# A change to a kernel

A Trainium2 kernel in Tile. Each change is traced through the code before it is run; then its result is given, and at the end why.

## The kernel

This version passes the check below. Parts that the changes do not touch are left out, as marked.

~~~python
import math
from contextlib import ExitStack, nullcontext
import concourse.bass as bass
import concourse.tile as tile
from concourse import mybir
from concourse.masks import make_identity
from concourse._compat import with_exitstack
F32 = mybir.dt.float32
BF16 = mybir.dt.bfloat16
I32 = mybir.dt.int32
AF = mybir.ActivationFunctionType
ALU = mybir.AluOpType
AX = mybir.AxisListType
PSUM = bass.MemoryType.PSUM
DRAM = bass.MemoryType.DRAM
P = 128
# ... lines 17 to 21 left out
WC = 512
DI = 512
NG = DI // P
DS = 16
# ... lines 26 to 38 left out
def gnn_kernel(ctx: ExitStack, tc: tile.TileContext, n: int, a: dict, out: bass.AP):
# ... lines 40 to 42 left out
    consts = ctx.enter_context(tc.tile_pool(name="consts", bufs=1))
    keep = ctx.enter_context(tc.tile_pool(name="keep", bufs=1))
    small = ctx.enter_context(tc.tile_pool(name="small", bufs=4))
# ... lines 46 to 53 left out
    def load(pool, name):
        t = pool.tile(list(a[name].shape), F32, name=name)
# ... lines 56 to 62 left out
    def rstd_of(dst, var):
        std = small.tile([P, var.shape[1]], F32, name="std")
        nc.scalar.activation(std, var, AF.Sqrt, bias=eps_t)
# ... lines 66 to 70 left out
    def standardize(dst, y, mean, rstd):
        nc.vector.tensor_scalar(dst, y, mean, rstd, op0=ALU.subtract, op1=ALU.mult)
# ... lines 73 to 78 left out
    def transposed(pool, psum, src, name):
        pt = psum.tile([P, D // P, P], F32, name="ps")
# ... lines 81 to 83 left out
        nc.scalar.copy(t, pt)
        return t
    def aggregate(atp, psum, it, rhs, cols, jh=JH, source=None):
# ... lines 87 to 91 left out
            at = atp.tile([P, jh, P], F32, name="at")
# ... lines 93 to 97 left out
    def attend(pool, psum, w, rhs):
        acc = psum.tile([P, D], F32, name="acc")
        for j0 in range(0, nt, 4):
            m = min(4, nt - j0)
            pt = psum.tile([P, 4, P], F32, name="ps")
# ... lines 103 to 105 left out
            nc.scalar.copy(wt[:, :m, :], pt[:, :m, :])
# ... lines 107 to 111 left out
    def projections(wpool, psum):
# ... lines 113 to 116 left out
        for k in range(2):
            pt = psum.tile([DA, P], F32, name="ps")
            nc.tensor.transpose(pt, w1[:, k, :], ident)
            wt = wpool.tile([DA, P], F32, name=f"w1t{k}")
            nc.scalar.copy(wt, pt)
            pw = psum.tile([P, DA], F32, name="ps")
            nc.tensor.matmul(pw, wt, w2, start=True, stop=True)
            for h in range(2):
                nc.scalar.copy(wkq[h][:, k, (1 - h) * DA:(2 - h) * DA], pw)
    with tc.tile_pool(name="l1b", bufs=1) as wpool, tc.tile_pool(name="l1at", bufs=2) as l1at:
        X0 = F[:, :, :D]
        with tc.tile_pool(name="l0", bufs=1) as pool, tc.tile_pool(name="l0w", bufs=2) as work, \
                tc.tile_pool(name="l0at", bufs=4) as atp, \
                tc.tile_pool(name="l0p", bufs=2, space=PSUM) as psum:
            xa = pool.tile([P, nt, D + 1], F32, name="xa")
            nc.vector.memset(xa[:, :, D:], 1.0)
            for it in range(nt):
                if it:
                    acc = aggregate(atp, psum, it, xa, D + 1)
                else:
                    acc = aggregate(atp, psum, it, xa, D + 1, J0, a["x"])
                    w0 = load(pool, "w0")
                xt = work.tile([P, D // P, P], F32, name="xt")
                nc.sync.dma_start(xt, a["xT"][:, :, it * P:(it + 1) * P])
                deg = small.tile([P, 1], F32, name="deg")
                nc.vector.tensor_scalar_add(deg, acc[:, D:D + 1], 1.0)
                nc.vector.reciprocal(rdeg[:, it:it + 1], deg)
                m = work.tile([P, D], F32, name="m")
                nc.vector.tensor_scalar_mul(m, acc[:, :D], rdeg[:, it:it + 1])
                mt = transposed(work, psum, m, "mt")
                po = psum.tile([P, D], F32, name="po")
                for k in range(4):
                    nc.tensor.matmul(po, xt[:, k, :] if k < 2 else mt[:, k - 2, :], w0[:, k, :],
                                     start=(k == 0), stop=(k == 3))
                y = work.tile([P, D], F32, name="y")
                nc.vector.tensor_add(y, po, xa[:, it, :D])
                layernorm(X0[:, it, :], y)
                if it == nt // 2:
                    projections(pool, psum)
# ... lines 156 to 162 stand in the diff
                return tmp.tile([P, NG, 3 + WC], F32, name="t")
            gw = load(wpool, "gcn_w")
            w_dt = wpool.tile([32 * (NG - 1) + DTR, P + D + P], F32, name="w_dt")
            gb, one = w_dt[0:1, P:P + D], w_dt[0:1, P + D:]
            nc.sync.dma_start(gb, bass.AP(tensor=a["gcn_b"].tensor, offset=a["gcn_b"].offset, ap=[[0, 1], [1, D]]))
            nc.vector.memset(one, 1.0)
            def by_channel(name):
                t = wpool.tile([P, D // P], F32, name=name)
                nc.sync.dma_start(t, bass.AP(tensor=a[name].tensor, offset=a[name].offset, ap=[[1, P], [P, D // P]]))
                return t
            g1, b1 = by_channel("ln1_g"), by_channel("ln1_b")
            w_in, conv_w, conv_b, b_dt, d_skip, w_out, A = (
                load(wpool, x) for x in ("w_in", "conv_w", "conv_b", "b_dt", "D_skip", "w_out", "A_log"))
            nc.scalar.activation(A, A, AF.Exp)
            nc.vector.tensor_scalar_mul(A, A, -1.0)
            carry = wpool.tile([P, DS, NG], F32, name="carry")
            nc.vector.memset(carry, 0.0)
            last = wpool.tile([P, NG, 3], F32, name="last")
            nc.vector.memset(last, 0.0)
            w_sp = wpool.tile([P, NG, 32 * (NG - 1) + DTR], F32, name="w_sp")
            nc.vector.memset(w_sp, 0.0)
            for g in range(NG):
                nc.sync.dma_start(w_dt[32 * g:32 * g + DTR, :P], a["w_dt"][:, g * P:(g + 1) * P])
                nc.sync.dma_start(w_sp[:, :, 32 * g:32 * g + DTR], a["w_xp"][:, :, :DTR])
            for k in range(2):
                nc.sync.dma_start(w_sp[:, :, 32 * k + DTR:32 * k + DTR + DS],
                                  a["w_xp"][:, :, DTR + k * DS:DTR + (k + 1) * DS])
            wg = wpool.tile([P, 2, D + 2], F32, name="wg")
            nc.sync.dma_start(wg[:, :, :D], a["gat_w"])
            for k, v in enumerate(("attn_src", "attn_dst")):
                r = scratch()[:, 0, :D]
                nc.sync.dma_start(r, bass.AP(tensor=a[v].tensor, offset=a[v].offset, ap=[[0, P], [1, D]]))
                for i in range(2):
                    scr = scratch()[:, 0, :D]
                    nc.vector.scalar_tensor_tensor(scr, wg[:, i, :D], 1.0, r, op0=ALU.mult, op1=ALU.mult,
                                                   accum_out=wg[:, i, D + k:D + k + 1])
            mhalf = wpool.tile([P, 4], F32, name="mhalf")
            nc.vector.memset(mhalf, -0.5)
            ends = []
            while not ends or ends[-1] < npad:
                prev = ends[-1] if ends else 0
                ends.append(min(npad, prev + min(WC, (len(ends) + 1) * P)))
# ... lines 205 to 210 stand in the diff
            def convolve():
                rest = []
                full = 0
                for it in range(nt):
                    cb = cpsum.tile([P, 2, D], F32, name="cb")
                    acc, tp = cb[:, 0, :], cb[:, 1, :]
                    for j in range(nt):
                        if j % JC == 0:
                            m = min(JC, nt - j)
                            at = l1at.tile([P, JC, P], F32, name="at")
                            nc.sync.dma_start(at[:, :m, :], a["adjT"][it][:, j:j + m, :])
                        nc.tensor.matmul(acc, at[:, j % JC, :], X0[:, j, :], start=(j == 0), stop=(j == nt - 1))
                        if j % JC == JC - 1:
                            if rest:
                                rest.pop(0)()
                            yield full
                    m = cwork.tile([P, D], F32, name="m")
                    nc.scalar.copy(m, acc)
                    if rest:
                        rest.pop(0)()
                    yield full
                    if rest:
                        rest.pop(0)()
                        full += 1
                    for k in range(2):
                        nc.tensor.transpose(tp[:, k * P:(k + 1) * P], m[:, k * P:(k + 1) * P], ident)
                    mt = cwork.tile([P, D], F32, name="m")
                    nc.scalar.copy(mt, tp)
# ... lines 239 to 241 left out
                    h = cwork.tile([P, D], F32, name="hn")
# ... lines 243 to 250 left out
                    def norm(h=h, rs=rs, nb=nb):
                        tc.keep_in_program_order(nc.scalar.activation(h, h, AF.Identity, scale=rs, bias=nb))
                    def turn(it=it, h=h):
                        c = next(x for x in range(nch) if it * P < ends[x])
                        i = it * P - starts[c]
                        if i == 0:
                            hTs[c] = ch.tile([P, D // P, WC], F32, name="hT")
                        pt = psum.tile([P, WC], F32, name="ps")
                        for k in range(2):
                            nc.tensor.transpose(pt[:, k * P:(k + 1) * P], h[:, k * P:(k + 1) * P], ident)
                        for k in range(2):
                            nc.scalar.activation(hTs[c][:, k, i:i + P], pt[:, k * P:(k + 1) * P], AF.Identity,
                                                 scale=g1[:, k:k + 1], bias=b1[:, k:k + 1])
                    rest = [measure, lambda: None, norm, turn]
                    while it == 0 and rest:
                        rest.pop(0)()
# ... lines 267 to 275 left out
            def pump(steps=1, tiles=0):
                nonlocal done
                while steps > 0 or done < min(tiles, nt):
                    t = next(stream, None)
                    if t is None:
                        return values()
                    done, steps = t, steps - 1
            def values():
# ... lines 284 to 288 left out
                pt = psum.tile([P, WC], F32, name="ps")
                for k in range(2):
                    nc.tensor.transpose(pt[:, k * P:(k + 1) * P], X[:, it, k * P:(k + 1) * P], ident)
                xt = cwork.tile([P, D], F32, name="m")
                nc.scalar.copy(xt, pt[:, :D])
                po = psum.tile([P, WC], F32, name="ps")
                for k in range(2):
                    nc.tensor.matmul(po[:, :D + 2], xt[:, k * P:(k + 1) * P], wg[:, k, :], start=(k == 0), stop=(k == 1))
                nc.scalar.copy(col[:, it, :], po[:, D:D + 2])
                g = F[:, it, D:]
                nc.scalar.activation(g, col[:, it, 0:1], AF.Exp, scale=0.2)
                nc.scalar.mul(F[:, it, :D], po[:, :D], g)
            def project(c, g, w):
                ps = psum.tile([P, WC], F32, name="ps")
                for k in range(2):
                    nc.tensor.matmul(ps[:, :w], w_in[:, k, g * P:(g + 1) * P], hTs[c][:, k, :w],
                                     start=(k == 0), stop=(k == 1))
                return ps[:, :w]
            def head(c):
                w = ends[c] - starts[c]
                xc = scratch()
                nc.gpsimd.tensor_copy(xc[:, :, :3], last)
                u = us[c] = ch.tile([P, NG, WC], F32, name="u", bufs=1)[:, :, :w]
                for g in range(NG + 1):
                    if g < NG:
                        nc.scalar.copy(xc[:, g, 3:3 + w], project(c, g, w))
                        nc.scalar.activation(u[:, g, :], xc[:, g, 0:w], AF.Identity, scale=conv_w[:, g, 0:1],
                                             bias=conv_b[:, g:g + 1])
# ... lines 317 to 329 stand in the diff
                                     start=(g == 0), stop=(g == NG - 1))
                left = scratch()[:w_sp.shape[2], 0, :w]
                nc.scalar.copy(left, ps[:w_sp.shape[2], :w])
                bc = rows_of[c] = l1d.tile([2, DS, w], F32, name=f"bc{c}")
                for k in range(2):
                    nc.sync.dma_start(bc[k], left[32 * k + DTR:32 * k + DTR + DS])
                yield None
                v, e = (scratch()[:, :, :w] for _ in range(2))
                for g0 in range(0, NG, 2):
                    pair = [psum.tile([P, WC], F32, name="ps") for _ in range(2)]
                    with tc.high_priority():
                        for g, ps in enumerate(pair, g0):
                            k = slice(32 * g, 32 * g + DTR)
                            nc.tensor.matmul(ps[:, :w], w_dt[k, :P], left[k], start=True, stop=True)
                    for g, ps in enumerate(pair, g0):
# ... lines 345 to 363 stand in the diff
            def gate_input(c, i):
                m = us[c].shape[2] // P
                if i == 0:
                    szs[c] = ch.tile([P, WC // P, DI], F32, name="sz", bufs=1)[:, :m, :]
                ps = psum.tile([P, DI], F32, name="ps")
                for k in range(2):
# ... lines 370 to 410 stand in the diff
                        nc.tensor.matmul(y[:, g * P:(g + 1) * P], h[:, g, i * P:(i + 1) * P], ident, is_transpose=True,
                                         start=(first and g == 0), stop=(last and g == NG - 1))
            def gate(c, ys):
                for i, y in enumerate(ys):
                    nc.vector.tensor_mul(szs[c][:, i, :], y, szs[c][:, i, :])
            def gated(c, i):
                pt = psum.tile([P, NG, P], F32, name="ps")
                for g in range(NG):
                    nc.tensor.transpose(pt[:, g, :], szs[c][:, i, g * P:(g + 1) * P], ident)
                gt = tmp.tile([P, NG, P], F32, name="gt", bufs=1)
                nc.scalar.copy(gt, pt)
                return gt
            def residual(c, i, gt):
                it = starts[c] // P + i
                po = psum.tile([P, WC], F32, name="ps")[:, :D]
                for g in range(NG):
                    nc.tensor.matmul(po, gt[:, g, :], w_out[:, g, :], start=(g == 0), stop=(g == NG - 1))
                nc.vector.tensor_add(X[:, it, :], X0[:, it, :], po)
            def back(c):
                m = szs[c].shape[1]
                mv = small.tile([P, WC // P, 2], F32, name="mvc")
                ahead = gated(c, 0)
                for i in range(m):
                    gt, ahead = ahead, gated(c, i + 1) if i + 1 < m else None
                    residual(c, i, gt)
                    stats(mv[:, i, :], X[:, starts[c] // P + i, :])
                rs = small.tile([P, WC // P], F32, name="rsc")
                power(rs[:, :m], mv[:, :m, 1])
                nb = small.tile([P, WC // P], F32, name="nbc")
                nc.gpsimd.tensor_tensor(nb[:, :m], mv[:, :m, 0], rs[:, :m], op=ALU.mult)
                nc.gpsimd.tensor_scalar(nb[:, :m], nb[:, :m], -1.0, None, op0=ALU.mult)
                yield
                for i in range(m):
                    it = starts[c] // P + i
                    x = nc.scalar.activation(X[:, it, :], X[:, it, :], AF.Identity, scale=rs[:, i:i + 1], bias=nb[:, i:i + 1])
                    if i == 0:
                        tc.keep_in_program_order(x)
                nonlocal ready
# ... lines 449 to 502 stand in the diff
            for i in range(m):
                it = starts[nch - 1] // P + i
                gt, ahead = ahead, gated(nch - 1, i + 1) if i + 1 < m else None
                residual(nch - 1, i, gt)
                mv = small.tile([P, 2], F32, name="mv")
                stats(mv, X[:, it, :])
                rs, nb = (small.tile([P, 1], F32, name=x) for x in ("rs", "nb"))
                power(rs, mv[:, 1:2])
                nc.gpsimd.tensor_scalar(nb, mv[:, 0:1], rs, -1.0, op0=ALU.mult, op1=ALU.mult)
                nc.scalar.activation(X[:, it, :], X[:, it, :], AF.Identity, scale=rs, bias=nb)
                while valued < ready:
                    values()
                ready = it + 1
            while valued < nt:
                values()
    half = nt // 2 * P
    nseg = npad // SEG
    with tc.tile_pool(name="l3", bufs=1) as pool, tc.tile_pool(name="l3d", bufs=1, space=DRAM) as dram:
        kT = [pool.tile([2 * DA, half], F32, name=f"kT{p}") for p in range(2)]
        qd = [dram.tile([nt, 2 * DA, P], F32, name=f"qd{p}") for p in range(2)]
        mhalf = pool.tile([P, 1], F32, name="mhalf")
        nc.vector.memset(mhalf, -0.5)
        def power(rs, mv):
            nc.gpsimd.tensor_scalar(rs, mv[:, 1:2], EPS, None, op0=ALU.add)
            nc.gpsimd.tensor_tensor(rs, rs, mhalf, op=ALU.pow)
        def key_and_query(work, ps, p, it, xt):
            h, j = divmod(it * P, half)
            for k in range(2):
                nc.tensor.matmul(ps, wkq[h][:, k, :], xt[:, k, :], start=(k == 0), stop=(k == 1))
            key, query = (slice(x * DA, (x + 1) * DA) for x in (h, 1 - h))
            nc.scalar.copy(kT[p][key, j:j + P], ps[key, :])
            q = work.tile([2 * DA, P], F32, name="q")
            nc.scalar.copy(q[query, :], ps[query, :])
            for x in (0, DA):
                nc.sync.dma_start(qd[p][it, x:x + DA, :], q[query, :])
        def layer2_any():
            with tc.tile_pool(name="l2", bufs=1) as pool, tc.tile_pool(name="l2w", bufs=2) as work, \
                    tc.tile_pool(name="l2p", bufs=3, space=PSUM) as psum:
# ... lines 541 to 546 left out
                for it in range(nt):
# ... lines 548 to 551 left out
                    nc.scalar.copy(H[:, it, :], po)
                    for k, v in enumerate((asr, ads)):
# ... lines 554 to 556 left out
                for j0 in range(0, nt, 4):
                    m = min(4, nt - j0)
                    pt = psum.tile([P, 4, P], F32, name="ps")
                    for j in range(m):
                        nc.tensor.transpose(pt[:, j, :], col[:, j0 + j, 0:1].to_broadcast([P, P]), ident)
                    nc.scalar.copy(src[:, j0 * P:(j0 + m) * P], pt[:, :m, :].rearrange("p a b -> p (a b)"))
                for it in range(nt):
# ... lines 564 to 569 left out
                    nc.scalar.activation(sn, src[:, :n], AF.Identity, bias=col[:, it, 1:2])
# ... lines 571 to 575 left out
                    nc.scalar.activation(sn, sn, AF.Exp, bias=neg)
# ... lines 577 to 585 left out
                    nc.scalar.activation(ex, ex, AF.Exp)
                    nc.vector.scalar_tensor_tensor(o, o, 0.0, X[:, it, :], op0=ALU.max, op1=ALU.add)
                    nc.vector.scalar_tensor_tensor(X[:, it, :], ex, -1.0, o, op0=ALU.add, op1=ALU.add)
# ... lines 589 to 594 left out
                    key_and_query(work, psum.tile([P, P], F32, name="ps"), 0, it, xt)
        with tc.tile_pool(name="l2c", bufs=1) as cpool:
            fit = cpool.tile([1, 1], I32, name="fit")
            ats = [cpool.tile([P, min(JH, nt - j0), P], F32, name=f"at{j0}") for j0 in range(0, nt, JH)]
            for k, at in enumerate(ats):
                nc.sync.dma_start(at, a["adjT"][0][:, k * JH:k * JH + at.shape[1], :])
            with tc.tile_pool(name="l2a", bufs=1) as wpool, \
                    tc.tile_pool(name="l2p", bufs=3, space=PSUM) as psum:
# ... lines 603 to 606 left out
                pm = psum.tile([2, P], F32, name="ps")
# ... lines 608 to 612 left out
                ps = psum.tile([1, 1], F32, name="ps")
# ... lines 614 to 618 left out
                nc.scalar.activation(q, col[:, :, 0], AF.Exp, scale=0.8)
                eps = cpool.tile([P, nt], F32, name="eps")
                nc.scalar.activation(eps, col[:, :, 1], AF.Exp, scale=-1.0)
                nc.vector.tensor_scalar_mul(eps, eps, 1e-8)
                r = cpool.tile([P, npad], F32, name="r")
                for j0 in range(0, nt, 4):
                    m = min(4, nt - j0)
                    pt = psum.tile([P, 4, P], F32, name="ps")
                    for j in range(m):
                        nc.tensor.transpose(pt[:, j, :], col[:, j0 + j, 1:2].to_broadcast([P, P]), ident)
                    nc.scalar.activation(r[:, j0 * P:(j0 + m) * P], pt[:, :m, :].rearrange("p a b -> p (a b)"),
                                         AF.Exp, scale=-0.8)
            def layer2():
                with tc.tile_pool(name="l2", bufs=1) as pool, tc.tile_pool(name="l2w", bufs=2) as work, \
                        tc.tile_pool(name="l2at", bufs=4) as atp, \
                        tc.tile_pool(name="l2p", bufs=3, space=PSUM) as psum:
                    def project(it):
                        xt = transposed(work, psum, X[:, it, :], "xt")
                        key_and_query(work, psum.tile([P, P], F32, name="ps"), 0, it, xt)
                    for it in range(nt):
                        acc = psum.tile([P, D + 1], F32, name="acc")
                        for j0 in range(0, nt, JH):
                            m = min(JH, nt - j0)
                            if it:
                                at = atp.tile([P, JH, P], F32, name="at")
# ... lines 644 to 647 left out
                            nc.vector.tensor_tensor(
                                w[:, :m, :], r[:, None, it * P:(it + 1) * P].to_broadcast([P, m, P]),
                                q[:, j0:j0 + m, None].to_broadcast([P, m, P]), op=ALU.max)
# ... lines 651 to 662 left out
                        nc.scalar.activation(ex, ex, AF.Exp)
                        o = work.tile([P, D], F32, name="o")
                        nc.scalar.activation(o, acc[:, :D], AF.Relu, scale=den)
                        nc.vector.scalar_tensor_tensor(o, ex, -1.0, o, op0=ALU.add, op1=ALU.add)
# ... lines 667 to 671 left out
                        nc.gpsimd.tensor_scalar(X[:, it, :], o, mv[:, 0:1], rs, op0=ALU.subtract, op1=ALU.mult)
# ... lines 673 to 681 left out
        for k, x in enumerate((-0.5, -1.0, 0.3, 1.5)):
# ... lines 683 to 689 left out
        if npad > n:
            nc.vector.reduce_sum(valid, ident[:, P - (npad - n):], axis=AX.X)
            nc.vector.tensor_scalar(valid, valid, -1.0, 1.0, op0=ALU.mult, op1=ALU.add)
# ... lines 693 to 697 left out
        here = tc.keep_in_program_order
        def in_order(op):
            return lambda *x, **k: tc.keep_in_program_order(op(*x, **k))
        def scores(work, psum, p, q, e):
            copy = in_order(nc.scalar.copy) if p else nc.scalar.copy
# ... lines 703 to 705 left out
            for c0 in range(0, half, KC):
                pl = psum.tile([P, 2, 512], F32, name="sc", bufs=1)
                ws = [min(KC, n - c0 - h * half) for h in range(2)]
                with tc.high_priority() if not p else nullcontext():
                    for h, w in enumerate(ws):
# ... lines 711 to 716 left out
                if ws[0] == ws[1]:
                    copy(halves[:, :, c0:c0 + ws[0]], pl[:, :, :ws[0]])
                else:
                    for h, w in enumerate(ws):
                        copy(halves[:, h, c0:c0 + w], pl[:, h, :w])
                yield
        def aggregated(atp, psum, it, rhs, each=J3):
# ... lines 724 to 726 left out
                at = atp.tile([P, J3, P], F32, name="at")
# ... lines 728 to 734 left out
        def diffused(work, atp, psum, p, it, out, each=J3):
# ... lines 736 to 738 left out
            if p:
                s = work.tile([P, D], F32, name="s")
                nc.sync.dma_start(s, sd[it])
                nc.gpsimd.tensor_tensor(t, t, s, op=ALU.add)
# ... lines 743 to 746 left out
            nc.vector.scalar_tensor_tensor(d, acc, rd, t, op0=ALU.mult, op1=ALU.add)
            out.append(d)
        def attended(work, psum, e, rhs, tp=2, copy=nc.scalar.copy):
            acc = psum.tile([P, D], F32, name="acc")
            for j0 in range(0, nt, 4):
# ... lines 752 to 756 left out
                copy(wt[:, :m, :], pt[:, :m, :])
# ... lines 758 to 762 left out
        def last_of(steps):
            *_, x = steps
# ... lines 765 to 779 left out
        def crossing(work, v, top, base, lim, add=ALU.add, reached=ALU.is_ge):
            k = top.shape[1]
            cs = work.tile([P, k], F32, name="cs", bufs=1)
            nc.vector.tensor_tensor_scan(cs, ones[:, :k], top, initial=base, op0=ALU.mult, op1=add)
# ... lines 784 to 793 left out
        def search_short(work, sm, e, total, v, kept):
# ... lines 795 to 799 left out
            nc.scalar.activation(e, e, AF.Exp, bias=neg, accum_out=total)
            nc.scalar.activation(top, top, AF.Exp, bias=neg)
# ... lines 802 to 806 left out
        def search_long(work, sm, e, total, v, kept, halves=False):
# ... lines 808 to 814 left out
            here(nc.scalar.activation(junk, e, AF.Exp, bias=neg[:, 0:1], scale=0.5, accum_out=root))
            yield
            here(nc.scalar.activation(e, e, AF.Exp, bias=neg[:, 1:2], accum_out=total))
# ... lines 818 to 827 left out
            here(nc.scalar.activation(junk, e, AF.Relu, bias=nc1, accum_out=f1))
            yield
            here(nc.scalar.activation(junk, e, AF.Sign, bias=c1, scale=-1.0, accum_out=sg))
            yield
            nc.vector.tensor_scalar(k1, sg, -0.5, npad / 2, op0=ALU.mult, op1=ALU.add)
            nc.vector.scalar_tensor_tensor(m1, k1, c1, f1, op0=ALU.mult, op1=ALU.add)
            rc, na = t("rc"), t("na")
            nc.vector.reciprocal(rc, c1)
            nc.vector.tensor_scalar(na, m1, lim, rc, op0=ALU.add, op1=ALU.mult)
            den, nu, p, q = t("den"), t("nu"), t("p"), t("q")
            nc.vector.tensor_scalar(den, k1, 0.5, UNDER, op0=ALU.mult, op1=ALU.add)
            nc.vector.reciprocal(den, den)
            nc.vector.tensor_scalar(nu, na, UNDER, den, op0=ALU.add, op1=ALU.mult)
            nc.vector.tensor_scalar(p, nu, 0.0, 1.0, op0=ALU.max, op1=ALU.add)
# ... lines 842 to 848 left out
            nc.gpsimd.tensor_tensor(big, k1, na, op=ALU.subtract)
            nc.gpsimd.tensor_scalar(big, big, 32.0, HUGE, op0=ALU.is_lt, op1=ALU.mult)
            s, dm, ends, same = t("s"), t("dm"), t1(sm, "ends", 2), t("same")
            nc.gpsimd.tensor_tensor(s, c2, c1, op=ALU.subtract)
            nc.gpsimd.tensor_scalar(same, s, 0.0, None, op0=ALU.is_equal)
            nc.gpsimd.tensor_tensor(s, s, same, op=ALU.add)
            nc.gpsimd.tensor_scalar(ends, factors[:, 2:], k1, 1.0, op0=ALU.mult, op1=ALU.max)
            yield
            here(nc.scalar.activation(junk, e, AF.Relu, bias=nc2, accum_out=f2))
            yield
            here(nc.scalar.activation(junk, e, AF.Sign, bias=c2, scale=-1.0, accum_out=sg))
            yield
            nc.vector.tensor_scalar(k2, sg, -0.5, npad / 2, op0=ALU.mult, op1=ALU.add)
            nc.vector.scalar_tensor_tensor(m2, k2, c2, f2, op0=ALU.mult, op1=ALU.add)
# ... lines 863 to 865 left out
            nc.vector.tensor_scalar(s, s, ends[:, 0:1], ends[:, 1:2], op0=ALU.max, op1=ALU.min)
            nc.vector.reciprocal(s, s)
            c3 = t("c3")
            nc.vector.scalar_tensor_tensor(c3, c2, UNDER, m2, op0=ALU.mult, op1=ALU.add)
            nc.vector.tensor_scalar(c3, c3, lim, s, op0=ALU.add, op1=ALU.mult)
            nc.vector.scalar_tensor_tensor(c3, c3, c2, big, op0=ALU.add, op1=ALU.max)
            rest, base = t("rest"), t("base")
            cand = candidates(work)
            for h, r in enumerate((rest, base)):
# ... lines 875 to 882 left out
            nc.gpsimd.tensor_scalar(base, base, rest, total, op0=ALU.add, op1=ALU.subtract)
# ... lines 884 to 886 left out
            cs = crossing(work, v, top, base, lim, ALU.subtract, ALU.is_le)
# ... lines 888 to 893 left out
            nc.vector.tensor_scalar(upper, upper, v, 0.0, op0=ALU.is_equal, op1=ALU.add, accum_out=r[:, :1])
            nc.vector.tensor_sub(r[:, :1], r[:, 1:], r[:, :1])
            drops = sm.tile([P, 2, 8], F32, name="drop")
            nc.vector.tensor_tensor(drops, count[:, None, :].to_broadcast([P, 2, 8]),
                                    r[:, :, None].to_broadcast([P, 2, 8]), op=ALU.is_ge)
            nc.vector.tensor_scalar(drops, drops, -HUGE, v, op0=ALU.mult, op1=ALU.add)
            sums = t1(sm, "sums", 2)
            for i, c in enumerate((0, half)):
                drop = drops[:, i, :]
                part = e[:, c:c + half]
                with tc.issue_after(bound[0].ins):
# ... lines 905 to 919 left out
        def first(work, psum, it, acc, f, xf):
# ... lines 921 to 924 left out
            for i, v in enumerate((xf, xa)):
# ... lines 926 to 932 left out
            for k in range(4):
                mm = nc.tensor.matmul(ps[:, 0, :], xt[:, k, :], (u1 if k < 2 else u2)[:, 0, k % 2, :],
                                      start=(k == 0), stop=(k == 3))
                if k == 0:
                    tc.keep_in_program_order(mm)
# ... lines 938 to 944 left out
            nc.scalar.copy(Y[:, it, :], ps[:, 1, :])
            nc.scalar.copy(G[:, it, :], pg[:, 0, :])
            key_and_query(work, pg[:, 1, :P], 1, it, xt[:, 2:, :])
            yield
        def second(work, psum, it, acc, f, xf):
            h = work.tile([P, D], F32, name="h")
            nc.vector.scalar_tensor_tensor(h, acc, f, xf, op0=ALU.mult, op1=ALU.add)
            xb = work.tile([P, D], F32, name="t")
            nc.gpsimd.tensor_tensor(xb, X[:, it, :], b3, op=ALU.add)
# ... lines 954 to 958 left out
            nc.gpsimd.tensor_scalar(h, h, mv[:, 0:1], rs, op0=ALU.subtract, op1=ALU.mult)
            nc.gpsimd.tensor_tensor(h, h, g3, op=ALU.mult)
            nc.gpsimd.tensor_tensor(h, h, xb, op=ALU.add)
# ... lines 962 to 969 left out
            here(nc.scalar.activation(h, h, AF.Identity, scale=rs, bias=nb))
# ... lines 971 to 973 left out
        def unresolved(sm, psum, p):
# ... lines 975 to 977 left out
            nc.vector.scalar_tensor_tensor(a, tot, -TOP_P, kept, op0=ALU.mult, op1=ALU.add)
            nc.vector.scalar_tensor_tensor(f1, tot, tol, a, op0=ALU.mult, op1=ALU.add)
            nc.vector.tensor_scalar(f1, f1, 0.0, None, op0=ALU.is_ge)
            nc.vector.tensor_sub(a, a, v)
            nc.vector.scalar_tensor_tensor(f2, tot, -tol, a, op0=ALU.mult, op1=ALU.add)
            nc.vector.scalar_tensor_tensor(f1, f2, 0.0, f1, op0=ALU.is_lt, op1=ALU.mult)
            nc.vector.tensor_scalar(f1, f1, -1.0, 1.0, op0=ALU.mult, op1=ALU.add)
# ... lines 985 to 991 left out
        def both(*parts):
            parts = list(parts)
            while parts:
                parts = [x for x in parts if next(x, parts) is not parts]
        with tc.tile_pool(name="l3w", bufs=2) as work, tc.tile_pool(name="l3s", bufs=4) as sm, \
                tc.tile_pool(name="l3at", bufs=3) as atp:
# ... lines 998 to 1004 left out
            with tc.tile_pool(name="l3p", bufs=2, space=PSUM) as psum:
                es, searches, xfs, todo = {}, {}, [], None
                for i in range(-1, nt):
                    parts = []
                    if i + 1 < nt:
                        parts.append(start(0, i + 1, es, searches, search_short))
                    more = range(len(xfs), min(nt, i + DL + 1))
                    for j in more[:1]:
                        parts.append(diffused(work, atp, psum, 0, j, xfs))
                    both(*parts)
                    if todo is not None:
                        next(todo)
                    if i + 1 < nt:
                        next(searches[i + 1])
                    for j in more[1:]:
                        both(diffused(work, atp, psum, 0, j, xfs))
                    if i >= 0:
                        f = normalizer(sm, kepts[0][:, i:i + 1], tots[0][:, i:i + 1])
                        values = attended(work, psum, es[i], X)
                        next(values)
                        if todo is not None:
                            next(todo)
                        todo = first(work, psum, i, last_of(values), f, xfs[i])
                        next(todo)
                both(todo)
                fl0 = unresolved(sm, psum, 0)
            with tc.tile_pool(name="l3q", bufs=3, space=PSUM) as psum:
                es, searches, xfs = {}, {}, []
                result = iter(())
                for i in range(-2, nt + 1):
                    def search(t):
                        if 0 <= t < nt:
                            next(searches[t])
                    values, logits, spread = iter(()), iter(()), iter(())
                    if 0 < i:
                        values = attended(work, psum, es[i - 1], G, 3, in_order(nc.scalar.copy))
# ... lines 1041 to 1044 left out
                    def slot(products, looks, pair=False):
                        if pair:
                            next(logits, None)
                        for _ in range(products * len(more)):
                            next(spread, None)
                        if pair:
                            next(logits, None)
                        next(values, None)
# ... lines 1053 to 1055 left out
                    next(result, None)
# ... lines 1057 to 1059 left out
                    next(logits, None)
                    next(result, None)
                    for _ in range(3 * len(more)):
                        next(spread, None)
                    next(logits, None)
                    search(i + 2)
                    next(values, None)
                    search(i)
                    next(result, None)
                    slot(3, i + 1, True)
                    slot(3, i + 1, True)
                    for _ in result:
# ... lines 1072 to 1081 left out
                    if 0 < i:
                        f = normalizer(sm, kepts[1][:, i - 1:i], tots[1][:, i - 1:i])
                        result = second(work, psum, i - 1, next(values), f, xfs[i - 1])
# ... lines 1085 to 1091 left out
        def top_p(work, sm, pw, e, total):
# ... lines 1093 to 1098 left out
            for step in (8, 4, 2, 1):
# ... lines 1100 to 1102 left out
                nc.vector.scalar_tensor_tensor(c, d, lo, c, op0=ALU.add, op1=ALU.mult)
# ... lines 1104 to 1106 left out
            for k in range(23):
                over()
                nc.vector.tensor_scalar(d, mass, lim, 0.5 if k < 22 else 1.0, op0=ALU.is_ge, op1=ALU.subtract)
                nc.vector.scalar_tensor_tensor(c, d, bits[:, k:k + 1], c, op0=ALU.mult, op1=ALU.add)
# ... lines 1111 to 1114 left out
            nc.vector.tensor_scalar(ties, ties, d, 1.0, op0=ALU.mult, op1=ALU.add)
            nc.vector.tensor_scalar(junk, e, c, None, op0=ALU.is_equal)
            r = work.tile([P, n], F32, name="rank", bufs=1)
            nc.vector.tensor_tensor_scan(r, junk, junk, initial=0.0, op0=ALU.add, op1=ALU.max)
# ... lines 1119 to 1123 left out
        def again(p, it):
            with tc.tile_pool(name="l3w", bufs=2) as work, tc.tile_pool(name="l3s", bufs=1) as sm, \
                    tc.tile_pool(name="l3at", bufs=2) as atp, tc.tile_pool(name="l3p", bufs=2, space=PSUM) as psum:
# ... lines 1127 to 1135 left out
                nc.vector.tensor_scalar(neg, m8[:, 0:1], -1.0, math.log(1.5), op0=ALU.mult, op1=ALU.add)
                nc.scalar.activation(e, e, AF.Exp, bias=neg, accum_out=total)
# ... lines 1138 to 1141 left out
                both((second if p else first)(work, psum, it, acc, f, xfs[0]))
# ... lines 1143 to 1149 left out
def kernel(**inputs):
# ... lines 1151 to 1154 left out
    n = i["x"].shape[0]
    nt = -(-n // P)
    npad = nt * P
    def rows(w):
        return w.reshape(w.shape[0] // P, P, *w.shape[1:]).swapaxes(0, 1)
    x = np.pad(i["x"], ((0, npad - n), (0, 0)))
    adj = np.pad(i["adj"], ((0, npad - n), (0, npad - n)))
    u = {k: np.stack([rows(m.T) for m in i[f"L3_gnn_{k}"]], 1) for k in ("U1", "U2")}
    arrays = {
        "x": rows(x),
        "xT": rows(x.T),
        "adj": adj[:, :n],
        "adjT": adj.reshape(nt, P, nt, P).transpose(0, 3, 2, 1),
        "w0": rows(i["L0_gnn_W"].T),
        "gcn_w": rows(i["L1_gnn_gcn_w"]),
# ... lines 1170 to 1172 left out
        "w_in": rows(i["L1_gnn_w_in"]),
        "conv_w": rows(i["L1_gnn_conv_w"]),
        "conv_b": rows(i["L1_gnn_conv_b"]),
        "w_xp": rows(i["L1_gnn_w_xp"]),
        "w_dt": i["L1_gnn_w_dt"],
        "b_dt": rows(i["L1_gnn_b_dt"]),
        "A_log": rows(i["L1_gnn_A_log"]),
        "D_skip": rows(i["L1_gnn_D_skip"]),
        "w_out": rows(i["L1_gnn_w_out"]),
        "gat_w": rows(i["L2_gnn_W"].T),
        "attn_src": i["L2_gnn_attn_src"],
        "attn_dst": i["L2_gnn_attn_dst"],
        "W1": rows(i["L3_gnn_W1"].T),
        "W2": i["L3_gnn_W2"].T,
        "W3": rows(i["L3_gnn_W3"].T),
# ... lines 1188 to 1194 left out
    aps = {
        k: nc.dram_tensor(f"in_{k}", v.shape, mybir.dt.from_np(v.dtype), kind="ExternalInput").ap()
# ... lines 1197 to 1203 left out
~~~

## The check

Each version is built for the chip and then run in the instruction-level simulator with its race detector on. The run must end, and the outputs must be finite and agree with the reference within bounds. A version can fail by a data race, a semaphore race, a deadlock, NaN or inf, wrong values, a read of memory that it has not written, or a refusal by the build. The simulator fills memory that was never written with NaN and refuses most reads of bytes that still belong to an earlier tile. Tile gives a tile its slot at its first write; tiles of one tag take their slots in the order in which the code first writes them, while other ready work may be reordered; a deadlock over slots is found when the kernel is built.

## Change 1, to the kernel above

~~~diff
--- before.py
+++ after.py
@@ -156,7 +156,8 @@
         with tc.tile_pool(name="l1aw", bufs=1) as cwork, tc.tile_pool(name="l1c", bufs=2) as ch, \
                 tc.tile_pool(name="l1t", bufs=3) as tmp, tc.tile_pool(name="l1s", bufs=2) as work, \
                 tc.tile_pool(name="l1y", bufs=1, space=PSUM) as ypsum, \
-                tc.tile_pool(name="l1p", bufs=3, space=PSUM) as psum, \
+                tc.tile_pool(name="l1p", bufs=1, space=PSUM) as psum, \
+                tc.tile_pool(name="l1a", bufs=2, space=PSUM) as apsum, \
                 tc.tile_pool(name="l1d", bufs=1, space=DRAM) as l1d, \
                 tc.tile_pool(name="l1q", bufs=1, space=PSUM) as cpsum:
             def scratch():
@@ -205,6 +206,7 @@
             nch = len(ends)
             starts = [0] + ends[:-1]
             hTs, us, szs, rows_of = {}, {}, {}, {}
+            pin = tc.keep_in_program_order
             def power(rs, var):
                 nc.gpsimd.tensor_scalar(rs, var, EPS, None, op0=ALU.add)
                 nc.gpsimd.tensor_tensor(rs, rs, mhalf[:, :var.shape[1]], op=ALU.pow)
@@ -317,13 +319,14 @@
                     if g:
                         ug = u[:, g - 1, :]
                         for k in range(1, 4):
-                            nc.vector.scalar_tensor_tensor(ug, xc[:, g - 1, k:k + w], conv_w[:, g - 1, k:k + 1], ug,
-                                                           op0=ALU.mult, op1=ALU.add)
+                            pin(nc.vector.scalar_tensor_tensor(ug, xc[:, g - 1, k:k + w], conv_w[:, g - 1, k:k + 1],
+                                                               ug, op0=ALU.mult, op1=ALU.add))
                     if g < NG:
                         yield None
                 nc.gpsimd.tensor_copy(last, xc[:, :, w:w + 3])
                 yield None
-                nc.scalar.activation(u, u, AF.Silu)
+                for g in range(NG):
+                    nc.scalar.activation(u[:, g, :], u[:, g, :], AF.Silu)
                 ps = psum.tile([P, WC], F32, name="ps")
                 for g in range(NG):
                     nc.tensor.matmul(ps[:w_sp.shape[2], :w], w_sp[:, g, :], u[:, g, :],
@@ -345,19 +348,21 @@
                         nc.scalar.activation(v[:, g, :], ps[:, :w], AF.Identity, bias=b_dt[:, g:g + 1])
                         nc.scalar.activation(e[:, g, :], ps[:, :w], AF.Abs, bias=b_dt[:, g:g + 1])
                     yield None
-                nc.scalar.activation(e, e, AF.Exp, scale=-1.0)
                 e1 = scratch()[:, :, :w]
-                nc.scalar.activation(e1, e, AF.Identity, bias=1.0)
+                for g in range(NG):
+                    nc.scalar.activation(e[:, g, :], e[:, g, :], AF.Exp, scale=-1.0)
+                    nc.scalar.activation(e1[:, g, :], e[:, g, :], AF.Identity, bias=1.0)
                 yield None
-                nc.vector.scalar_tensor_tensor(e, e1, 1.0, e, op0=ALU.subtract, op1=ALU.subtract)
+                pin(nc.vector.scalar_tensor_tensor(e, e1, 1.0, e, op0=ALU.subtract, op1=ALU.subtract))
                 yield None
-                nc.scalar.activation(e1, e1, AF.Ln)
+                for g in range(NG):
+                    nc.scalar.activation(e1[:, g, :], e1[:, g, :], AF.Ln)
                 yield None
-                nc.vector.tensor_sub(e1, e1, e)
-                dt = ch.tile([P, NG, WC], F32, name="dt", bufs=1)[:, :, :w]
-                nc.vector.scalar_tensor_tensor(dt, v, 0.0, e1, op0=ALU.max, op1=ALU.add)
-                du = by_group(ch.tile([P, NG * (1 + WC)], F32, name="du", bufs=1), w)
-                nc.vector.tensor_mul(du[:, :, 1:], dt, u)
+                pin(nc.vector.tensor_sub(e1, e1, e))
+                dt = ch.tile([P, NG, WC], F32, name="dt", bufs=2)[:, :, :w]
+                pin(nc.vector.scalar_tensor_tensor(dt, v, 0.0, e1, op0=ALU.max, op1=ALU.add))
+                du = ch.tile([P, NG, WC], F32, name="du", bufs=1)[:, :, :w]
+                pin(nc.vector.tensor_mul(du, dt, u))
                 for g in range(NG):
                     nc.scalar.mul(u[:, g, :], u[:, g, :], d_skip[:, g:g + 1])
                 yield c, dt, du
@@ -370,41 +375,36 @@
                     nc.tensor.matmul(ps, hTs[c][:, k, i * P:(i + 1) * P], w_in[:, k, DI:],
                                      start=(k == 0), stop=(k == 1))
                 nc.scalar.copy(szs[c][:, i, :], ps)
-            dAs, dbs = ([cwork.tile([P, NG * (1 + WC)], F32, name=f"{x}{i}") for i in range(m)]
-                        for x, m in (("dA", 2), ("db", 3)))
-            def by_group(t, w):
-                return t[:, :NG * (1 + w)].rearrange("p (g w) -> p g w", g=NG)
-            lines = [cwork.tile([P, 2, 1 + WC], F32, name=f"row{i}") for i in range(3)]
-            for r in lines:
-                nc.vector.memset(r[:, 0, 0:1], 1.0)
-            def row(c, s):
+            hs, prods = ([cwork.tile([P, NG, WC], F32, name=f"{x}{i}") for i in range(2)] for x in ("h", "hc"))
+            lines = [cwork.tile([P, 2, WC], F32, name=f"row{i}") for i in range(3)]
+            def row(k):
+                c, s = states[k]
                 w = us[c].shape[2]
-                r = lines[(c * DS + s) % 3][:, :, :1 + w]
-                nc.sync.dma_start(r[:, :, 1:], rows_of[c][None, :, s, :].to_broadcast([P, 2, w]))
+                r = lines[k % 3][:, :, :w]
+                nc.sync.dma_start(r, rows_of[c][None, :, s, :].to_broadcast([P, 2, w]))
                 return r
-            def decay(x, s):
-                c, dt, du = x
+            def decay(k, g):
+                c, dt, _ = xs[states[k][0]]
                 w = dt.shape[2]
-                dA = by_group(dAs[s % 2], w)
-                if s < 2 and (c == 0 or w != ends[c - 1] - starts[c - 1]):
-                    nc.gpsimd.memset(dA[:, :, 0:1], 0.0)
-                for g in range(NG):
-                    nc.scalar.activation(dA[:, g, 1:], dt[:, g, :], AF.Exp, scale=A[:, g, s:s + 1])
-                nc.scalar.copy(du[:, :, 0], carry[:, s, :])
-            def feed(x, s, B):
-                du = x[2]
-                w = du.shape[2] - 1
-                tc.keep_in_program_order(nc.vector.tensor_mul(
-                    by_group(dbs[(x[0] * DS + s) % 3], w), du, B[:, 0:1, :].to_broadcast([P, NG, 1 + w])))
-            def scan(x, s):
-                w = x[1].shape[2]
-                h = dbs[(x[0] * DS + s) % 3]
-                m = NG * (1 + w)
-                nc.vector.tensor_tensor_scan(h[:, :m], dAs[s % 2][:, :m], h[:, :m],
-                                             initial=0.0, op0=ALU.mult, op1=ALU.add)
-                h = by_group(h, w)
-                nc.scalar.copy(carry[:, s, :], h[:, :, w])
-                return h[:, :, 1:]
+                dA = apsum.tile([P, WC], F32, name="dA")[:, :w]
+                with tc.high_priority():
+                    nc.scalar.activation(dA, dt[:, g, :], AF.Exp, scale=A[:, g, states[k][1]:states[k][1] + 1])
+                return dA
+            def feed(k):
+                du = xs[states[k][0]][2]
+                w = du.shape[2]
+                nc.gpsimd.tensor_tensor(hs[k % 2][:, :, :w], du, rows[k][:, 0:1, :].to_broadcast([P, NG, w]), op=ALU.mult)
+            def scan(k, g, dA):
+                c, s = states[k]
+                h = hs[k % 2][:, g, :dA.shape[1]]
+                pin(nc.vector.tensor_tensor_scan(h, dA, h, initial=carry[:, s, g:g + 1] if c else 0.0,
+                                                 op0=ALU.mult, op1=ALU.add))
+            def product(k):
+                h, r = hs[k % 2], rows.pop(k)
+                w = r.shape[2]
+                g = prods[k % 2][:, :, :w]
+                pin(nc.vector.tensor_mul(g, h[:, :, :w], r[:, 1:2, :].to_broadcast([P, NG, w])))
+                return g
             def add_up(ys, h, first=False, last=False):
                 for i, y in enumerate(ys):
                     for g in range(NG):
@@ -449,54 +449,54 @@
                 ready = ends[c] // P
                 yield
             pump(tiles=ends[0] // P)
-            x = None
+            xs = {}
             for i, x in enumerate(head(0)):
                 if i % 2:
                     pump()
+            xs[0] = x
             states = [(c, s) for c in range(nch) for s in range(DS)]
-            rows = [row(*states[0]), row(*states[1])]
-            decay(x, 0)
-            feed(x, 0, rows[0])
+            rows = {k: row(k) for k in range(2)}
+            for k in range(2):
+                feed(k)
+            dAs = [decay(0, g) for g in range(2)]
             ys = ahead = None
-            for c in range(nch):
+            for k, (c, s) in enumerate(states):
                 w = us[c].shape[2]
-                for s in range(DS):
-                    if s + 1 < DS:
-                        nxt = (x, s + 1)
-                    else:
-                        nxt = (y, 0) if c + 1 < nch else None
-                    k = c * DS + s + 2
-                    if k < len(states):
-                        rows.append(row(*states[k]))
-                    if nxt:
-                        decay(*nxt)
-                    h = scan(x, s)
-                    if s == 0 and c:
+                if k + 2 < len(states):
+                    rows[k + 2] = row(k + 2)
+                for g in range(NG):
+                    scan(k, g, dAs.pop(0))
+                    if g < 2:
+                        dAs.append(decay(k, g + 2))
+                    elif k + 1 < len(states):
+                        dAs.append(decay(k + 1, g - 2))
+                with tc.high_priority():
+                    nc.scalar.copy(carry[:, s, :], hs[k % 2][:, :, w - 1])
+                if DS - 13 <= s < DS - 1 and c + 1 < nch:
+                    if s == DS - 13:
+                        pump(steps=0, tiles=ends[c + 1] // P)
+                        ahead = head(c + 1)
+                    xs[c + 1] = next(ahead)
+                h = product(k)
+                if k + 2 < len(states):
+                    feed(k + 2)
+                if s == 0:
+                    if c:
                         gate(c - 1, ys)
-                    if nxt:
-                        feed(*nxt, rows[1])
-                    nc.vector.tensor_mul(h, h, rows.pop(0)[:, 1:2, 1:].to_broadcast([P, NG, w]))
-                    if s == 0:
-                        ys = [ypsum.tile([P, DI], F32, name=f"y{i}") for i in range(w // P)]
-                        add_up(ys, us[c], first=True)
-                    add_up(ys, h, last=(s == DS - 1))
-                    if s == 0 and c:
-                        tail = back(c - 1)
-                    if s in (0, 4) and c:
-                        next(tail)
-                    if 2 <= s < 2 + w // P:
-                        gate_input(c, s - 2)
-                    if s == 8:
-                        nc.scalar.activation(szs[c], szs[c], AF.Silu)
-                    if c or s % 4 < 3:
-                        pump()
-                    if DS - 13 <= s < DS - 1 and c + 1 < nch:
-                        if s == DS - 13:
-                            pump(steps=0, tiles=ends[c + 1] // P)
-                            ahead = head(c + 1)
-                        y = next(ahead)
-                if c + 1 < nch:
-                    x = y
+                    ys = [ypsum.tile([P, DI], F32, name=f"y{i}") for i in range(w // P)]
+                    add_up(ys, us[c], first=True)
+                add_up(ys, h, last=(s == DS - 1))
+                if s == 0 and c:
+                    tail = back(c - 1)
+                if s in (0, 4) and c:
+                    next(tail)
+                if 2 <= s < 2 + w // P:
+                    gate_input(c, s - 2)
+                if s == 8:
+                    for i in range(w // P):
+                        nc.scalar.activation(szs[c][:, i, :], szs[c][:, i, :], AF.Silu)
+                if c or s % 4 < 3:
+                    pump()
             gate(nch - 1, ys)
             m = us[nch - 1].shape[2] // P
             ahead = gated(nch - 1, 0)
~~~

### Trace

1. The diff, hunk by hunk.
- Pools: PSUM pool `l1p` (`psum`, tag `ps`) goes from `bufs=3` to `bufs=1`. A new pool `l1a` (`apsum`) has `bufs=2`.
- `pin` becomes an alias of `tc.keep_in_program_order`.
- `head`: the convolution steps are pinned and `Silu` is split by group.
- `head`, second part: `Exp`, `Identity` and `Ln` are split by group. `dt` goes to `bufs=2`, `du` loses its carry column, and the VectorE steps are pinned.
- Scan section: `dAs`, `dbs` and `by_group` go. `hs` and `prods` (two each) come in. `decay` now writes PSUM tile `dA`, `feed` moves to GpSimd, `scan` runs per group, and `product` is new.
- Main loop: flattened over `states`, with rows and feeds two ahead.

2. PSUM banks. `ypsum` has `y0`..`y3` at most (`w // P` with `WC = 512`), so 4 banks. `ps` takes 1, `dA` takes 2 (512 fp32 is 2 KiB) and `cb` takes 1 (2×256 fp32). The sum is 8 of 8, so it fits.

3. `apsum` slots. The start makes `decay(0, 0)` and `decay(0, 1)`. At k=0, g=0, `scan` pops tile 0 and then `decay(0, 2)` needs that slot. Its reader is already in the code, so it frees. At g=2, `decay(1, 0)` follows the same way, always two ahead. `dA` is written by ScalarE as fp32, which PSUM takes. The scan has one PSUM tensor input and one SBUF input, which is within the Trainium skill's limit of one PSUM tensor input for a VectorE instruction.

4. Are `xs`, `rows_of` and `us` set in time? `head` yields 4 times in its group loop, then once after `last`, once after `bc`, twice over `g0`, once after `e1`, once after the subtraction, once after `Ln`, and finally the tuple: 12. The loop calls `next(ahead)` for s = 3..14, also 12. `feed(k + 2)` at s=14 comes after that last `next`. `row(k + 2)` at s=14 needs `rows_of[c + 1]`, which is set at the sixth call (s=8). `decay(k + 1, 0)` at s=15 finds `xs[c + 1]`. The names hold.

5. `du` with `bufs=1`: the next chunk's `du` is written at s=14, and the last reader of the old one is `feed` for state 15, issued at s=13. That feed waits for `product(13)`, which precedes the pinned write in code. No cycle there. `dt` is still read by `decay` at s=15 while the next `dt` is written at s=14, which its two slots cover.

6. `hs` and `carry`. `feed(k + 2)` rewrites `hs[k % 2]` after `product(k)` and the carry copy, which are in code before it, and Tile tracks both. With c=0 the scan starts at 0.0. With c≥1 it reads `carry[:, s, g:g + 1]`, copied at state s of the previous chunk. `prods[k % 2]` is rewritten two states later, after `add_up` has been traced. GpSimd's `feed` touches SBUF only.

7. Users of `ps` with one slot. In `head`, `pair = [psum.tile(...) for _ in range(2)]` writes two tiles before the code's reads of the first. Does the second matmul block the first tile's readers? The `Identity` and `Abs` activations for tile 0 depend on matmul 0 alone and are on ScalarE, unpinned. They can be scheduled before matmul 1, so the pair can drain through one slot.

8. `values()`: `pt` is copied to `xt`, then `po` is written. `pt`'s reader does not need `po`. `project`, `gate_input` and `turn` write one tile and drain it.

9. `back(c)` is different. The code is `gt, ahead = ahead, gated(c, i + 1) if i + 1 < m else None`, then `residual(c, i, gt)`. The right side runs first, so for m=2, i=0 the order of first writes on `ps` is: `pt0` (from `gated(c, 0)`), `pt1` (from `gated(c, 1)`), `po0` (from `residual(c, 0)`).
   - `gated` ends with `gt = tmp.tile([P, NG, P], F32, name="gt", bufs=1)` and `nc.scalar.copy(gt, pt)`: one slot for `gt`.
   - `pt0` is copied to `gt0` and frees `ps`. `pt1` takes `ps`.
   - The copy `pt1` → `gt1` needs the `gt` slot, which `gt0` holds until its readers finish. Those are `nc.tensor.matmul(po, gt[:, g, :], ...)` in `residual(c, 0)`.
   - Those matmuls first write `po0`, tag `ps`, whose only slot `pt1` holds until its copy into `gt1` is done.

10. Can reordering break this? Letting `po0` take `ps` before `pt1` would, but tiles of one tag are first written in code order, and `pt1` comes first. Letting `gt1` go elsewhere would need a second `gt` slot, and there is none. `po0` cannot use another pool: `residual` names `psum.tile([P, WC], F32, name="ps")`. With three slots `pt1` and `po0` were resident together, so the old count hid this; with one the cycle is closed.

11. Is m≥2 ever reached? `ends` starts at 128 and then grows by `min(WC, (len(ends) + 1) * P)`, so the second chunk is 256 wide and m=2 unless `npad` is at most 256. The value of n is not printed. The chunk rule up to 512 columns, the four `y` tiles and the top-p code for long rows suggest a larger n. The final chunk's loop has the same pattern with `gated(nch - 1, i + 1)` before `residual`.

12. Weighing. The new scan path, its carries, bank count and slots hold as traced. The cut of `l1p` to one buffer meets the single `gt` buffer: `gt1` waits for `residual(c, 0)`, which waits for `po0`, which waits for `pt1`, which waits for `gt1`. It does not depend on schedule once a chunk has two row tiles. The forecast is a deadlock over slots, found when the kernel is built.

Verdict before the run: it deadlocks (chance of passing: 4 in 100).

### Result

The version deadlocked.

~~~text
DeadlockException: Deadlock detected!
Tile dA_3505 (needed by I-3506, InstActivation from kernel.py::391) is waiting for a slot of tag 'dA' (without tag= or offset=, a tile's tag is its name) of pool 'l1a' (bufs=2); all of that tag's slots are held by dA_3416, dA_3419.
Tile ps_3468 (needed by I-3469, InstMatmult from kernel.py::427) is waiting for a slot of tag 'ps' (without tag= or offset=, a tile's tag is its name) of pool 'l1p' (bufs=1); all of that tag's slots are held by ps_3461.
Tile gt_3466 (needed by I-3467, InstTensorCopy from kernel.py::421) is waiting for a slot of tag 'gt' (without tag= or offset=, a tile's tag is its name) of pool 'l1t' (bufs=1); all of that tag's slots are held by gt_3459.
Tile cb_3633 (needed by I-3636, InstMatmult from kernel.py::224) is waiting for a slot of tag 'cb' (without tag= or offset=, a tile's tag is its name) of pool 'l1q' (bufs=1); all of that tag's slots are held by cb_3389.
Tile at_3741 (needed by I-3742, InstDMACopy from kernel.py::223) is waiting for a slot of tag 'at' (without tag= or offset=, a tile's tag is its name) of pool 'l1at' (bufs=2); all of that tag's slots are held by at_3634, at_3694.
Tile hn_3589 (needed by I-3590, InstActivation from kernel.py::245) is waiting for a slot of tag 'hn' (without tag= or offset=, a tile's tag is its name) of pool 'l1aw' (bufs=1); all of that tag's slots are held by hn_3361.
If the tiles on a line above must be live at the same time, raise bufs= for their tag or give some of them another tag.
  line 1200, in kernel: with tile.TileContext(nc) as tc:
~~~

## Trying a fix

Step 9 found it: `ps_3461` is `pt1`, `ps_3468` is `po0`, and `gt_3459`/`gt_3466` are `gt0`/`gt1`. A repair must put `residual` before the next `gated`; this adds no PSUM bank or SBUF bytes. The last chunk's loop has the same slip.

~~~diff
--- before.py
+++ after.py
@@ -432,6 +432,6 @@
                 ahead = gated(c, 0)
                 for i in range(m):
-                    gt, ahead = ahead, gated(c, i + 1) if i + 1 < m else None
-                    residual(c, i, gt)
+                    residual(c, i, ahead)
+                    ahead = gated(c, i + 1) if i + 1 < m else None
                     stats(mv[:, i, :], X[:, starts[c] // P + i, :])
                 rs = small.tile([P, WC // P], F32, name="rsc")
@@ -503,6 +503,6 @@
             for i in range(m):
                 it = starts[nch - 1] // P + i
-                gt, ahead = ahead, gated(nch - 1, i + 1) if i + 1 < m else None
-                residual(nch - 1, i, gt)
+                residual(nch - 1, i, ahead)
+                ahead = gated(nch - 1, i + 1) if i + 1 < m else None
                 mv = small.tile([P, 2], F32, name="mv")
                 stats(mv, X[:, it, :])
~~~

First writes on `ps` become `pt0`, `po0`, `pt1`, `po1`, and each tile's readers need no later `ps` tile, so `gt` frees before its next copy. PSUM stays at 8 banks and SBUF is unchanged. The remaining risk is a second wait over the single `ps` slot, for instance `turn` waiting for an `hT` slot, or a fault in the new scan that the build never reached. A pass looks more likely than not. Chance of passing: 77 in 100.

The patched version passed the check.

The run confirms that the cycle is gone and, in the simulator, that the new scan path gives right values; the patched version was not run on a chip. The patch cures the fault. "must put `residual` before the next `gated`" is too strong: step 10 shows that a second `gt` slot would also open the cycle. It gives up the one-ahead transposes in both loops; the swap in the final loop was not tested alone.

## Why change 1 failed

The rule is the settled one that a tag's tiles are first written in code order, applied to two tags at once: a tile fetched one ahead may hold the only slot of its tag only if it can be drained without a later tile of that tag. Before the change, the three slots of `l1p` let `pt1` and `po0` be resident together, so the single `gt` slot did no harm.

On a chip. The build stops while the instructions are being ordered, so no program exists and nothing reaches a chip.

The trace in hindsight. Steps 9 and 10 decided it and hold; step 10 also names the order that opens the cycle, `po0` before `pt1`. Step 11 rested partly on a guess, since n is not printed; the deadlock settles that a chunk with at least two row tiles is reached. Step 12 held the new scan path sound. The trace did not foresee the wait on `dA`, but the patched version passed with the scan lines unchanged, so that wait was no separate fault. The pass also bears out step 7: the `pair` in `head` drains through one slot.

To carry over. When a pool's `bufs` is cut, list the first writes of that tag in code order around any one-ahead prefetch, and check that a prefetched tile can drain without any later tile of that tag that the remaining slots cannot hold beside it.
